# Token tower: patch embedding, two attention blocks, two mixture-of-experts feed-forward layers

A Trainium2 kernel in raw Bass, and a series of changes to it. Each change is traced through the code, then its result is given.

After a setup block that loads constants and builds fixed tables, the kernel runs four blocks: patch embedding with latent attention, a first mixture-of-experts layer, a second attention, and a second mixture-of-experts layer. In each, Pool, ACT, DVE and PE loop over `NC` = 4 chunks with `Fori`, and `h` holds the running activations of all chunks in SBUF. SP streams weights through the two halves of `wstage`; ACT and DVE split them into a high and a low part, so that PE reaches full precision with `weave`. Inside a block, ordering between engines is by semaphores: a `Signal` turns chunk c and step k into the count `c * per + base + k`, and readers wait for that count. The helper `plain` places one extra semaphore instruction between a counted wait and the instruction that follows.

## The inputs

The reference program's inputs, by name, type and shape:

~~~text
x: float32 [32, 96, 96, 3]
L0_tok_W_proj: float32 [768, 192]
L0_tok_b_proj: float32 [192]
L0_tok_cls_token: float32 [1, 1, 192]
L0_tok_pos_embedding: float32 [37, 192]
L0_attn_basis_w: float32 [64, 192]
L0_attn_core: float32 [64, 64]
L0_attn_head_residual: float32 [12, 64, 64]
L0_attn_value_w: float32 [192, 192]
L0_attn_value_b: float32 [192]
L0_ffn_w1: float32 [192, 96]
L0_ffn_b1: float32 [96]
L0_ffn_w2: float32 [96, 8]
L0_ffn_b2: float32 [8]
L0_ffn_down_w: float32 [8, 192, 256]
L0_ffn_down_b: float32 [8, 256]
L0_ffn_up_w: float32 [8, 256, 192]
L0_ffn_gamma: float32 [192]
L0_ffn_beta: float32 [192]
L1_attn_w_qkv: float32 [192, 768]
L1_attn_temp: float32 [12, 1]
L1_attn_w_out: float32 [768, 192]
L1_attn_b_out: float32 [192]
L1_ffn_router_w: float32 [192, 8]
L1_ffn_w_gate: float32 [8, 192, 192]
L1_ffn_w_up: float32 [8, 192, 192]
L1_ffn_w_down: float32 [8, 192, 192]
L1_ffn_ws_gate: float32 [192, 768]
L1_ffn_ws_up: float32 [192, 768]
L1_ffn_ws_down: float32 [768, 192]
L1_ffn_sg_w: float32 [192, 1]
L1_ffn_sg_b: float32 [1]
~~~

## The kernel

This version passes the check below. Parts that the changes do not touch are left out, as marked.

~~~python
from contextlib import ExitStack
import concourse.bass as bass
from concourse import mybir
F32 = mybir.dt.float32
F32R = mybir.dt.float32r
U32 = mybir.dt.uint32
ALU = mybir.AluOpType
ACT = mybir.ActivationFunctionType
X = mybir.AxisListType.X
D = 192
DR = D - 128
NI, NTOK = 32, 37
NC, NP = 4, 4
RT = 2 * NTOK
NT = NP * RT
IMG = 2 * NP
KP = 6
NH, HD, RK = 12, 16, 64
NG, GH = 4, 3
VR = GH * NTOK
E0, T0 = 8, 16
T1R, T1 = 12, 18
QJ = 6
EPS = 1e-5
SELW = 64
C_ID, C_II = 0, 128
C_B = C_II + DR
C_SB = C_B + QJ * NH
C_VM = C_SB + QJ * 128
C_MAB = C_VM + GH
C_IOTA = C_MAB + 2
C_ALL = C_IOTA + E0
NSEL = (E0 + T1R + 1) * 128
SZ_TOK = KP * D
SZ_DN0, SZ_UP0 = T0 * 128, T0 * D
SZ_W1 = 96
SZ_GU = 2 * T1 * 128
SZ_DN1 = T1 * D
SZ_QKV = QJ * 128
SZ_WO = QJ * D
SZ_RT = 10
WST = 1024
class Signal:
    def __init__(self, take, name, per=1):
        self.take, self.name, self.per, self.held, self.base = take, name, per, None, 0
    @property
    def sem(self):
        if self.held is None:
            self.held = self.take(self.name)
        return self.held
    def at(self, c, k):
        return c * self.per + (self.base + k)
    def later(self, chunks):
        s = Signal(lambda _: self.sem, self.name, self.per)
        s.base = chunks * self.per
        return s
def tower(nc, a):
    with ExitStack() as ctx:
        body(nc, a, ctx)
def body(nc, a, ctx):
    def sb(name, shape, dt=F32):
        return ctx.enter_context(nc.sbuf_tensor(name, shape, dt))
    def sem(name):
        return ctx.enter_context(nc.semaphore(name))
    def sig(name, per=1):
        return Signal(sem, name, per)
    banks = ctx.enter_context(nc.psum_tensor("banks", [128, 8, 512], F32))
    const = sb("const", [128, C_ALL])
    selr = sb("selr", [SELW, NSEL], F32R)
    ident = const[:, C_ID:C_ID + 128]
    h = sb("h", [RT, NC * NP, D])
    xn = sb("xn", [RT, NP, D + DR])
    stats = sb("stats", [RT, NP, 6])
    mv = sb("mv", [RT, NP, 2])
    rstd = sb("rstd", [RT, NP])
# ... lines 76 to 94 left out
    zl = sb("zl", [128, 2, NT], F32R)
    gT = sb("gT", [SELW, NT], F32R)
    gx = sb("gx", [RT, NP, SELW])
    rt = sb("rt", [RT, 8, NP, 10])
    ri = sb("ri", [RT, NP, 8], U32)
    def kparts(t, base, n):
        return [t[:, base + i * n:base + (i + 1) * n] for i in range(4)]
    def weave(eng, out, parts, cs, mov, start, stop):
        H, L, RH, RL = parts
        mh, ml, mr = mov
        seq = [(H, mh), (L, mh), (RH, mr), (RL, mr), (H, ml)]
        for i, (w, m) in enumerate(seq):
            ins = eng.matmul(out, w[:, cs], m, start=start and i == 0, stop=stop and i == len(seq) - 1)
        return ins
    dma_w = [sem("stage0_loaded"), sem("stage1_loaded")]
    hi_done, lo_done = sem("weights_high_done"), sem("weights_low_done")
    const_in = sem("const_in")
    class Piece:
        def __init__(self, src, n, high, low):
            self.src, self.n, self.high, self.low = src, n, high, low
    def pieces_of(src, n, tensor, base_h, base_l):
        out = []
        for o in range(0, n, WST):
            m = min(WST, n - o)
            out.append(Piece(src[:, o:o + m], m, tensor[:, base_h + o:base_h + o + m],
                             tensor[:, base_l + o:base_l + o + m]))
        return out
    def rem_piece(src, nt, tensor, base):
        v = tensor[:, base:base + nt * 128].rearrange("p (t s f) -> p t s f", s=2, f=DR)
        m = WST // DR
        return [Piece(src[:, o * DR:min(o + m, nt) * DR], (min(o + m, nt) - o) * DR,
                      v[:, o:min(o + m, nt), 0, :], v[:, o:min(o + m, nt), 1, :]) for o in range(0, nt, m)]
    up0_main = 4 * SZ_DN0
# ... lines 128 to 156 left out
    for ps in order:
        first.append(n)
        n += len(ps)
    def load_pieces(eng, ps, n0):
        for i, p in enumerate(ps):
            n = n0 + i
            if n >= 2:
                eng.wait_ge(hi_done, n - 1)
                eng.wait_ge(lo_done, n - 1)
            eng.dma_start(wstage[:, n % 2, 0:p.n], p.src).then_inc(dma_w[n % 2], 16)
    def stage_like(n, p):
        v = wstage[:, n % 2, 0:p.n]
        return v.rearrange("p (t f) -> p t f", f=DR) if len(p.high.shape) == 3 else v
    def split_high(eng, ps, n0):
        for i, p in enumerate(ps):
            n = n0 + i
            eng.wait_ge(dma_w[n % 2], 16 * (n // 2 + 1))
            eng.activation(p.high, stage_like(n, p), ACT.Copy).then_inc(hi_done, 1)
    def split_low(eng, ps, n0):
        for i, p in enumerate(ps):
            n = n0 + i
            eng.wait_ge(hi_done, n + 1)
            eng.tensor_tensor(p.low, stage_like(n, p), p.high.bitcast(F32), ALU.subtract).then_inc(lo_done, 1)
    ROWS = ["pos", "bproj", "vb", "gamma", "beta", "bout"]
    row = {n: rows[:, i, :] for i, n in enumerate(ROWS)}
# ... lines 182 to 189 left out
    cfix = sem("rows_base_in")
    setup = sem("setup_vec")
    setup_pool = sem("setup_pool")
    selr_done = sem("selectors_rounded")
    with nc.Block() as block:
        @block.sync
        def _(sp):
            sp.dma_start(const[:], a["const"]).then_inc(const_in, 16)
            sp.dma_start(hrt[0:64], a["hrt"]).then_inc(const_in, 16)
            sp.dma_start(hrt[64:128], a["hrt"]).then_inc(const_in, 16)
            sp.dma_start(coret[0:64], a["coret"]).then_inc(const_in, 16)
            sp.dma_start(coret[64:128], a["coret"]).then_inc(const_in, 16)
            sp.dma_start(work[0:SELW, 2500:2500 + NSEL], a["sel"]).then_inc(const_in, 16)
            sp.dma_start(cols[:], a["cols"]).then_inc(const_in, 16)
            sp.dma_start(w2s[:], a["w_w2"]).then_inc(const_in, 16)
            sp.dma_start(tempc[:], a["temp"]).then_inc(const_in, 16)
            sp.dma_start(rows[0:NTOK, 0, :], a["pos"]).then_inc(const_in, 16)
            sp.dma_start(rows[NTOK:RT, 0, :], a["pos"]).then_inc(const_in, 16)
            for i, n in ((2, "vb"), (3, "gamma"), (4, "beta"), (5, "bout")):
                sp.dma_start(rows[:, i, :], a[n].partition_broadcast(RT)).then_inc(const_in, 16)
            sp.dma_start(b2r[:], a["b2"].partition_broadcast(RT)).then_inc(const_in, 16)
            sp.dma_start(sgb[:], a["sgb"].partition_broadcast(RT)).then_inc(const_in, 16)
            sp.dma_start(rows[:, 1, :], a["bproj"].partition_broadcast(RT)).then_inc(cfix, 16)
            sp.wait_ge(cfix, 16)
            sp.dma_start(rows[0:1, 1, :], a["cls"]).then_inc(const_in, 16)
            sp.dma_start(rows[NTOK:NTOK + 1, 1, :], a["cls"]).then_inc(const_in, 16)
        NCONST = 16 * 19
        @block.vector
        def _(dve):
            dve.memset(mbd, 0.0).then_inc(setup, 1)
            dve.memset(mhalf[:], -0.5).then_inc(setup, 1)
            dve.memset(gx[:], 0.0).then_inc(setup, 1)
            dve.wait_ge(const_in, NCONST)
            dve.tensor_reduce(hmean, hrt.rearrange("p h r -> p r h"), X, ALU.add).then_inc(setup, 1)
            dve.wait_ge(setup, 4)
            dve.tensor_tensor(ctmp, coret, hmean, ALU.subtract).then_inc(setup, 1)
            dve.wait_ge(setup, 5)
            dve.tensor_scalar(ctmp, ctmp, 1.0 / NH, None, ALU.mult).then_inc(setup, 1)
            dve.wait_ge(setup, 6)
            dve.tensor_tensor(hrt, hrt, ctmp.unsqueeze(1).to_broadcast([128, NH, RK]), ALU.add).then_inc(setup, 1)
            dve.wait_ge(setup, 7)
            for i in range(2):
                s = slice(64 * i, 64 * i + 64)
                dve.tensor_scalar(mbd[s, :, s], hrt[s], RK ** -0.5, None, ALU.mult).then_inc(setup, 1)
            dve.tensor_tensor(row["pos"], row["pos"], row["bproj"], ALU.add).then_inc(setup, 1)
            dve.tensor_copy(selr[:], work[0:SELW, 2500:2500 + NSEL]).then_inc(selr_done, 1)
        @block.gpsimd
        def _(pool):
            pool.memset(gT[:].bitcast(F32), 0.0).then_inc(setup_pool, 1)
    def hc(c, p=None):
        if p is None:
            return h[:, bass.ds(c * NP, NP), :]
        return h[:, c * NP + p, :] if isinstance(c, int) else h[:, bass.ds(c * NP + p, 1), :].rearrange("a b d -> a (b d)")
    def prep_signals(tag):
        return dict(st=sig(tag + "_stats", NP), tw=sig(tag + "_normed_twice", 1), mv=sig(tag + "_meanvar", NP), ve=sig(tag + "_vareps", 1),
                    rs=sig(tag + "_rstd", 1), xn=sig(tag + "_normed", NP), tf=sig(tag + "_turned", 2),
                    xh=sig(tag + "_xh", 1), xl=sig(tag + "_xl", 1), rh=sig(tag + "_xr_high", 1),
                    rl=sig(tag + "_xr_low", 1))
    def plain(eng):
        eng.sem_inc(wait_taken, 1)
    wait_taken = sem("wait_taken")
    PREP = prep_signals("norm")
    def new_prep(block_no):
        return {k: s.later(NC * block_no) for k, s in PREP.items()}
    def prep_dve(dve, s, c, h_ready, xn_free, split=True):
        for p in range(NP):
            dve.bn_stats(stats[:, p, :], hc(c, p)).then_inc(s["st"].sem, 1)
        for p in range(NP):
            dve.wait_ge(s["st"].sem, s["st"].at(c, p + 1))
            plain(dve)
            dve.bn_aggr(mv[:, p, :], stats[:, p, :]).then_inc(s["mv"].sem, 1)
        dve.wait_ge(s["mv"].sem, s["mv"].at(c, NP))
        dve.tensor_scalar(rstd[:], mv[:, :, 1], EPS, None, ALU.add).then_inc(s["ve"].sem, 1)
        dve.wait_ge(s["rs"].sem, s["rs"].at(c, 1))
        for p in range(NP):
            dve.tensor_scalar(xn[:, p, 0:D], hc(c, p), mv[:, p, 0:1], rstd[:, p:p + 1],
                              ALU.subtract, ALU.mult).then_inc(s["xn"].sem, 1)
    def prep_pool(pool, s, c):
        pool.wait_ge(s["ve"].sem, s["ve"].at(c, 1))
        pool.tensor_tensor(rstd[:], rstd[:], mhalf[:], ALU.pow).then_inc(s["rs"].sem, 1)
# ... lines 270 to 278 left out
    def halves(v):
        return v.rearrange("q (p s n) -> q s p n", p=NP, s=2)
    def prep_split_act(act, s, c, b0, b1, by_half=False):
        f = halves if by_half else (lambda v: v)
        g = (lambda v: v.rearrange("q (s p n) -> q s p n", p=NP, s=2)) if by_half else (lambda v: v)
        act.wait_ge(s["xn"].sem, s["xn"].at(c, NP))
        act.activation(xn[:, :, D:D + DR], xn[:, :, 128:D], ACT.Copy).then_inc(s["tw"].sem, 1)
# ... lines 286 to 289 left out
    def prep_split_dve(dve, s, c, b0, b1, by_half=False):
        f = halves if by_half else (lambda v: v)
        g = (lambda v: v.rearrange("q (s p n) -> q s p n", p=NP, s=2)) if by_half else (lambda v: v)
        dve.wait_ge(s["xh"].sem, s["xh"].at(c, 1))
        dve.tensor_tensor(g(xl[:]), f(banks[:, b0, 0:NT]), g(xh[:].bitcast(F32)), ALU.subtract).then_inc(s["xl"].sem, 1)
        dve.wait_ge(s["rh"].sem, s["rh"].at(c, 1))
        dve.tensor_tensor(g(xr[64:128]), f(banks[64:128, b1, 0:NT]), g(xr[64:128].bitcast(F32)),
                          ALU.subtract).then_inc(s["rl"].sem, 1)
# ... lines 298 to 317 left out
    xrep = big[:, bo + 2 * KP * NT:bo + 2 * KP * NT + 3 * IMG * VR].rearrange("q (k i m) -> q k i m", k=3, i=IMG)
    def repeat(eng, k, src):
        v = src[:].bitcast(F32).rearrange("q (i n) -> q i n", i=IMG).unsqueeze(2).to_broadcast([128, IMG, GH, NTOK])
        return v, xrep[:, k].rearrange("q i (r n) -> q i r n", r=GH)
    rep_done = [sig(n + "_repeated") for n in ("xh", "xl", "xr")]
    P1 = new_prep(0)
    x_in, x_hi, x_lo = sem("patches_in"), sig("patches_high"), sig("patches_low")
    tok_done, h0_done = sig("tok_done", 2), sig("tok_added", 2)
    lat_done, lat_ev = sig("latent_done"), sig("latent_out", 3)
    lbd_zero = sem("latent_blocks_zero")
    u_done, u_ev = sig("u_done", 4), sig("u_out", 4)
    s_done, mx_done, sub_done = sig("scores_done", NP), sig("score_max", NP), sig("scores_less_max", NP)
    e_done, sum_done, rec_done = sig("exp_done", NP), sig("prob_sum", NP), sig("prob_recip", NP)
    pt_done, pt_ev = sig("probs_turned", NP), sig("probs_turned_out", NP)
    v_done, v_ev = sig("values_done", NP), sig("values_out", NP)
    c_done, c_a, c_b, c_n, c_h = (sig("ctx_done", NP), sig("ctx_first_image", NP), sig("ctx_both", NP),
                                  sig("ctx_normed", NP), sig("ctx_added", NP))
    vb_done = sig("value_bias_added")
    with nc.Block() as block:
        @block.sync
        def _(sp):
            load_pieces(sp, order[0][:len(tok_p)], 0)
            load_pieces(sp, order[0][len(tok_p):], len(tok_p))
        @block.gpsimd
        def _(pool):
            with pool.Fori(0, NC) as c:
                pool.wait_ge(x_hi.sem, x_hi.at(c, 0))
                pool.wait_ge(x_lo.sem, x_lo.at(c, 0))
                pool.dma_start(xs, a["patches"][bass.ds(c * 128, 128), :]).then_inc(x_in, 16)
                prep_pool(pool, P1, c)
                pool.wait_ge(P1["xn"].sem, P1["xn"].at(c, NP))
                pool.tensor_tensor(hc(c), hc(c), row["vb"].unsqueeze(1).to_broadcast([RT, NP, D]),
                                   ALU.add).then_inc(vb_done.sem, 1)
                src, dst = repeat(pool, 2, xr)
                pool.wait_ge(P1["rh"].sem, P1["rh"].at(c, 1))
                pool.wait_ge(P1["rl"].sem, P1["rl"].at(c, 1))
                plain(pool)
                pool.tensor_copy(dst, src).then_inc(rep_done[2].sem, 1)
        @block.scalar
        def _(act):
            split_high(act, order[0], 0)
            with act.Fori(0, NC) as c:
                act.wait_ge(x_in, c * 16 + 16)
                act.wait_ge(tok_done.sem, tok_done.at(c, 0))
                act.activation(xsh, xs, ACT.Copy).then_inc(x_hi.sem, 1)
                act.wait_ge(u_done.sem, u_done.at(c, 0))
                prep_split_act(act, P1, c, 0, 1, True)
                src, dst = repeat(act, 0, xh)
                act.wait_ge(P1["xh"].sem, P1["xh"].at(c, 1))
                act.activation(dst, src, ACT.Copy).then_inc(rep_done[0].sem, 1)
                act.wait_ge(lat_done.sem, lat_done.at(c, 1))
                act.wait_ge(c_done.sem, c_done.at(c, 0))
                act.activation(lat, banks[:, 2, 0:148], ACT.Copy).then_inc(lat_ev.sem, 1)
                for i in range(2):
                    s = slice(64 * i, 64 * i + 64)
                    if i == 0:
                        act.wait_ge(lbd_zero, 1)
                    act.activation(lbd[s, :, NTOK * i:NTOK * (i + 1)],
                                   banks[s, 2, 0:148].rearrange("q (p n) -> q p n", p=NP),
                                   ACT.Copy).then_inc(lat_ev.sem, 1)
                for k in range(4):
                    act.wait_ge(u_done.sem, u_done.at(c, k + 1))
                    act.activation(uh[:, :, GH * k:GH * (k + 1), :],
                                   banks[:, 4 + k, 0:444].rearrange("q (h p n) -> q p h n", h=GH, p=NP),
                                   ACT.Copy).then_inc(u_ev.sem, 1)
                for p in range(NP):
                    act.wait_ge(sub_done.sem, sub_done.at(c, p + 1))
                    act.activation(sx[0:RT, p % 2], sx[0:RT, p % 2], ACT.Exp).then_inc(e_done.sem, 1)
                    act.wait_ge(pt_done.sem, pt_done.at(c, p + 1))
                    if p:
                        act.wait_ge(c_done.sem, c_done.at(c, p))
                    act.activation(pts[0:VR], banks[0:VR, 6, 0:NT].rearrange("q (g t) -> q g t", g=NG),
                                   ACT.Copy).then_inc(pt_ev.sem, 1)
                    act.wait_ge(c_done.sem, c_done.at(c, p + 1))
                    act.wait_ge(c_h.sem, c_h.at(c, p))
                    act.activation(uc[0:RT], banks[0:RT, 7, 0:D], ACT.Copy,
                                   scale=const[0:RT, C_MAB:C_MAB + 1]).then_inc(c_a.sem, 1)
        @block.vector
        def _(dve):
            dve.memset(lbd, 0.0).then_inc(lbd_zero, 1)
            split_low(dve, order[0], 0)
            with dve.Fori(0, NC) as c:
                dve.wait_ge(x_hi.sem, x_hi.at(c, 1))
                dve.tensor_tensor(xsl, xs, xsh.bitcast(F32), ALU.subtract).then_inc(x_lo.sem, 1)
                for i in range(2):
                    dve.wait_ge(tok_done.sem, tok_done.at(c, i + 1))
                    dve.tensor_tensor(h[:, bass.ds(c * NP + 2 * i, 2), :],
                                      banks[0:RT, i, 0:2 * D].rearrange("q (p f) -> q p f", p=2),
                                      row["pos"].unsqueeze(1).to_broadcast([RT, 2, D]),
                                      ALU.add).then_inc(h0_done.sem, 1)
                dve.wait_ge(h0_done.sem, h0_done.at(c, 2))
                plain(dve)
                prep_dve(dve, P1, c, None, None)
                prep_split_dve(dve, P1, c, 0, 1, True)
                src, dst = repeat(dve, 1, xl)
                dve.wait_ge(P1["xl"].sem, P1["xl"].at(c, 1))
                dve.tensor_copy(dst, src).then_inc(rep_done[1].sem, 1)
                def values(p):
                    dve.wait_ge(v_done.sem, v_done.at(c, p + 1))
                    if p:
                        dve.wait_ge(c_done.sem, c_done.at(c, p))
# ... lines 419 to 422 left out
                for p in range(NP):
                    S = banks[0:RT, 4 + p % 2, 0:444].rearrange("q (h m) -> q h m", h=NH)
# ... lines 425 to 446 left out
                    dve.tensor_tensor(hc(c, p), hc(c, p), uc[0:RT], ALU.add).then_inc(c_h.sem, 1)
        @block.tensor
        def _(pe):
            pe.wait_ge(lo_done, len(order[0]) if False else len(tok_p))
            with pe.Fori(0, NC) as c:
                pe.wait_ge(P1["xl"].sem, P1["xl"].at(c, 0))
                pe.wait_ge(P1["rl"].sem, P1["rl"].at(c, 0))
                for p in range(NP):
# ... lines 455 to 464 left out
                    if p % 2:
                        mm.then_inc(tok_done.sem, 1)
                pe.wait_ge(h0_done.sem, h0_done.at(c, 2))
                prep_pe(pe, P1, c, 0, 1)
# ... lines 469 to 478 left out
                for hd in range(NH):
                    mm = pe.matmul(banks[:, 4 + hd // GH, 148 * (hd % GH):148 * (hd % GH) + 148],
                                   mbd[:, hd, :], lat, start=True, stop=True)
                    if hd % GH == GH - 1:
                        mm.then_inc(u_done.sem, 1)
                def scores(p):
                    if p >= 2:
# ... lines 486 to 488 left out
                def values(p):
                    if p:
                        pe.wait_ge(v_ev.sem, v_ev.at(c, p))
                    for i in range(2):
                        rep = [xrep[:, k, NP * i + p, :] for k in range(3)]
                        H, L, RH, RL = vw
# ... lines 495 to 524 left out
    def gates_dve(dve, S, c, bank, first_layer):
# ... lines 526 to 531 left out
        def link(ins):
            count[0] += 1
            ins.then_inc(S["gv"].sem, 1)
            dve.wait_ge(S["gv"].sem, S["gv"].at(c, count[0]))
        def w8(v):
            return v.to_broadcast([RT, NP, 8])
        io = const[0:RT, C_IOTA:C_IOTA + 8].unsqueeze(1).to_broadcast([RT, NP, 8])
        lp = banks[0:RT, bank, 0:NP * 10].rearrange("q (p e) -> q p e", p=NP)
        dve.wait_ge(S["lg"].sem, S["lg"].at(c, 1))
        if first_layer:
            link(dve.tensor_tensor(lg, lp[:, :, 0:8], b2r[:].unsqueeze(1).to_broadcast([RT, NP, 8]), ALU.add))
        else:
            link(dve.tensor_copy(lg, lp[:, :, 0:8]))
            link(dve.tensor_scalar(one[4], lp[:, :, 8:9], sgb[:, 0:1], -1.0, ALU.add, ALU.mult))
        plain(dve)
        for p in range(NP):
            dve.max(tp[:, p, :], lg[:, p, :]).then_inc(S["gv"].sem, 1)
            count[0] += 1
        dve.wait_ge(S["gv"].sem, S["gv"].at(c, count[0]))
        plain(dve)
        for p in range(NP):
            dve.max_index(ri[:, p, :], tp[:, p, :], lg[:, p, :]).then_inc(S["gv"].sem, 1)
            count[0] += 1
        dve.tensor_tensor(ex, lg, w8(tp[:, :, 0:1]), ALU.subtract).then_inc(S["gs"].sem, 1)
        dve.wait_ge(S["gv"].sem, S["gv"].at(c, count[0]))
        link(dve.tensor_copy(idf, ri[:, :, 0:2]))
        link(dve.tensor_tensor(m0, io, w8(idf[:, :, 0:1]), ALU.is_equal))
        link(dve.tensor_tensor(m1, io, w8(idf[:, :, 1:2]), ALU.is_equal))
        link(dve.tensor_tensor(m0, m0, m1, ALU.add))
# ... lines 561 to 566 left out
        if first_layer:
            link(dve.tensor_scalar(one[2], one[2], 1e-8, None, ALU.add))
        link(dve.reciprocal(one[3], one[2]))
        if not first_layer:
            link(dve.tensor_scalar(one[4], one[4], 1.0, None, ALU.add))
            link(dve.reciprocal(one[5], one[4]))
            link(dve.tensor_scalar(one[4], one[5], -1.0, 1.0, ALU.mult, ALU.add))
            link(dve.tensor_tensor(one[3], one[3], one[4], ALU.mult))
        for i in range(2):
            dve.tensor_tensor(gx[:, :, 32 * i:32 * i + 8], pr, w8(one[3]), ALU.mult).then_inc(S["gx"].sem, 1)
            if not first_layer:
                dve.tensor_copy(gx[:, :, 32 * i + 8:32 * i + 9], one[5]).then_inc(S["gx"].sem, 1)
        assert count[0] == S["gv"].per, count[0]
    def gates_act(act, S, c, first_layer):
        act.wait_ge(S["gs"].sem, S["gs"].at(c, 1))
        if not first_layer:
            act.activation(rt[:, 7, :, 4:5], rt[:, 7, :, 4:5], ACT.Exp).then_inc(S["ga"].sem, 1)
            act.wait_ge(S["ga"].sem, S["ga"].at(c, 1))
        act.activation(rt[:, 1, :, 0:8], rt[:, 1, :, 0:8], ACT.Exp).then_inc(S["ge"].sem, 1)
    def gates_pe(pe, S, c, bank):
        pe.wait_ge(S["gx"].sem, S["gx"].at(c, S["gx"].per))
        plain(pe)
        for p in range(NP):
            mm = pe.transpose(banks[0:SELW, bank, RT * p:RT * p + RT], gx[:, p, :], ident[0:RT, 0:RT])
        mm.then_inc(S["gt"].sem, 1)
    def gates_out(dve, S, c, bank):
        dve.wait_ge(S["gt"].sem, S["gt"].at(c, 1))
        dve.tensor_copy(gT[:], banks[0:SELW, bank, 0:NT]).then_inc(S["gh"].sem, 1)
        dve.wait_ge(S["gh"].sem, S["gh"].at(c, 1))
        dve.tensor_tensor(gT[32:64], banks[32:64, bank, 0:NT], gT[32:64].bitcast(F32),
                          ALU.subtract).then_inc(S["gl"].sem, 1)
    def post_act(act, S, c):
        act.wait_ge(S["ac"].sem, S["ac"].at(c, 1))
        for i in range(2):
            act.activation(acc_sb[:, i, :], banks[:, i, 0:NT], ACT.Copy).then_inc(S["ae"].sem, 1)
# ... lines 602 to 611 left out
    def new_mix(tag, nt, gv, gxn):
        return dict(lg=sig(tag + "_logits"), gv=sig(tag + "_gate_steps", gv), gs=sig(tag + "_logits_less_max"),
                    ge=sig(tag + "_gate_exp"), ga=sig(tag + "_alpha_exp"), gx=sig(tag + "_gates", gxn),
                    gt=sig(tag + "_gates_turned"), gh=sig(tag + "_gates_high"), gl=sig(tag + "_gates_low"),
# ... lines 616 to 620 left out
    def down_pe(pe, S, c, t, nt, main_h, main_l, rem):
# ... lines 622 to 630 left out
        mm.then_inc(S["dn"].sem, 1)
        return mm
    MISC, GB = 7, 6
    P2 = new_prep(1)
    M0 = new_mix("ffn0", T0, 20, 2)
    r1_done, r1_act = sig("router_hidden"), sig("router_gelu")
    fst, fmv, fve, frs, fx, fg = (sig("out_stats", NP), sig("out_meanvar", NP), sig("out_vareps"), sig("out_rstd"),
                                  sig("out_normed", NP), sig("out_gamma"))
    fbeta = sig("beta_added")
    fadd = sig("moe_added", 2)
    fh = sig("ffn0_residual")
    with nc.Block() as block:
        @block.gpsimd
        def _(pool):
            with pool.Fori(0, NC) as c:
                prep_pool(pool, P2, c)
                pool.wait_ge(P2["xn"].sem, P2["xn"].at(c, NP))
                pool.tensor_tensor(hc(c), hc(c), row["beta"].unsqueeze(1).to_broadcast([RT, NP, D]),
                                   ALU.add).then_inc(fbeta.sem, 1)
                pool.wait_ge(fve.sem, fve.at(c, 1))
                pool.tensor_tensor(rstd[:], rstd[:], mhalf[:], ALU.pow).then_inc(frs.sem, 1)
        @block.scalar
        def _(act):
            with act.Fori(0, NC) as c:
                prep_split_act(act, P2, c, 2, 3)
                act.wait_ge(r1_done.sem, r1_done.at(c, 1))
                act.activation(g1, banks[0:96, MISC, 0:NT], ACT.Gelu, bias=cols[0:96, 16:17]).then_inc(r1_act.sem, 1)
                gates_act(act, M0, c, True)
                for t in range(T0):
                    act.wait_ge(M0["hd"].sem, M0["hd"].at(c, t + 1))
                    act.wait_ge(M0["g"].sem, M0["g"].at(c, max(t - 1, 0)))
                    act.activation(zbuf[:, t % 2], banks[:, 2 + t % 3, 0:NT], ACT.Gelu,
                                   bias=cols[:, t:t + 1]).then_inc(M0["z"].sem, 1)
                post_act(act, M0, c)
        @block.vector
        def _(dve):
            with dve.Fori(0, NC) as c:
                prep_dve(dve, P2, c, None, None)
                prep_split_dve(dve, P2, c, 2, 3)
                gates_dve(dve, M0, c, MISC, True)
                gates_out(dve, M0, c, MISC)
                for t in range(T0):
                    zz = t % 2
                    dve.wait_ge(M0["z"].sem, M0["z"].at(c, t + 1))
                    dve.wait_ge(M0["gb"].sem, M0["gb"].at(c, t + 1))
                    dve.tensor_tensor(zg[:, zz], zbuf[:, zz], banks[:, GB, 0:NT], ALU.mult).then_inc(M0["g"].sem, 1)
                    dve.wait_ge(M0["g"].sem, M0["g"].at(c, t + 1))
                    dve.wait_ge(M0["dn"].sem, M0["dn"].at(c, max(t - 1, 0)))
                    dve.tensor_copy(zh[:, zz], zg[:, zz]).then_inc(M0["zh"].sem, 1)
                    dve.wait_ge(M0["zh"].sem, M0["zh"].at(c, t + 1))
                    dve.tensor_tensor(zl[:, zz], zg[:, zz], zh[:, zz].bitcast(F32), ALU.subtract).then_inc(M0["zl"].sem, 1)
                for q in range(2):
                    dve.wait_ge(M0["po"].sem, M0["po"].at(c, q + 1))
                    dve.tensor_tensor(y0[:, 2 * q:2 * q + 2, :], banks[0:RT, 2 + q, 0:2 * D].rearrange("q (p f) -> q p f", p=2),
                                      xn[:, 2 * q:2 * q + 2, 0:D], ALU.add).then_inc(fadd.sem, 1)
                for p in range(NP):
                    dve.wait_ge(fadd.sem, fadd.at(c, p // 2 + 1))
                    dve.bn_stats(stats[:, p, :], y0[:, p, :]).then_inc(fst.sem, 1)
                for p in range(NP):
                    dve.wait_ge(fst.sem, fst.at(c, p + 1))
                    plain(dve)
                    dve.bn_aggr(mv[:, p, :], stats[:, p, :]).then_inc(fmv.sem, 1)
                dve.wait_ge(fmv.sem, fmv.at(c, NP))
                dve.tensor_scalar(rstd[:], mv[:, :, 1], EPS, None, ALU.add).then_inc(fve.sem, 1)
                dve.wait_ge(frs.sem, frs.at(c, 1))
                for p in range(NP):
                    dve.tensor_scalar(y0[:, p, :], y0[:, p, :], mv[:, p, 0:1], rstd[:, p:p + 1],
                                      ALU.subtract, ALU.mult).then_inc(fx.sem, 1)
                dve.wait_ge(fx.sem, fx.at(c, NP))
                dve.tensor_tensor(y0, y0, row["gamma"].unsqueeze(1).to_broadcast([RT, NP, D]), ALU.mult).then_inc(fg.sem, 1)
                dve.wait_ge(fg.sem, fg.at(c, 1))
                dve.wait_ge(fbeta.sem, fbeta.at(c, 1))
                dve.tensor_tensor(hc(c), hc(c), y0, ALU.add).then_inc(fh.sem, 1)
        @block.tensor
        def _(pe):
            w1 = kparts(small, 0, SZ_W1)
            dn = kparts(big, 0, SZ_DN0)
            um, ul = big[:, up0_main:up0_main + T0 * 128], big[:, up0_main + T0 * 128:up0_main + 2 * T0 * 128]
            ur = big[:, up0_rem:up0_rem + T0 * 128]
            with pe.Fori(0, NC) as c:
                prep_pe(pe, P2, c, 2, 3)
                prep_wait(pe, P2, c)
                mov = (xh[:], xl[:], xr[:])
                weave(pe, banks[0:96, MISC, 0:NT], w1, slice(0, 96), mov, True, True).then_inc(r1_done.sem, 1)
                def hidden(t):
                    if t >= 3:
                        pe.wait_ge(M0["z"].sem, M0["z"].at(c, t - 2))
                    weave(pe, banks[:, 2 + t % 3, 0:NT], dn, slice(128 * t, 128 * t + 128), mov,
                          True, True).then_inc(M0["hd"].sem, 1)
                hidden(0)
                hidden(1)
                pe.wait_ge(r1_act.sem, r1_act.at(c, 1))
                for p in range(NP):
                    mm = pe.matmul(banks[0:RT, MISC, 10 * p:10 * p + 8], g1[:, RT * p:RT * p + RT], w2s[:],
                                   start=True, stop=True)
                mm.then_inc(M0["lg"].sem, 1)
                gates_pe(pe, M0, c, MISC)
                pe.wait_ge(M0["gl"].sem, M0["gl"].at(c, 1))
                def spread(t):
                    e = t // 2
                    if t:
                        pe.wait_ge(M0["g"].sem, M0["g"].at(c, t))
                    pe.matmul(banks[:, GB, 0:NT], selr[:, 128 * e:128 * e + 128], gT[:],
                              start=True, stop=True).then_inc(M0["gb"].sem, 1)
                spread(0)
                for t in range(T0):
                    if t + 2 < T0:
                        hidden(t + 2)
                    mm = down_pe(pe, M0, c, t, T0, um, ul, ur)
                    if t + 1 < T0:
                        spread(t + 1)
                pe.wait_ge(M0["dn"].sem, M0["dn"].at(c, T0))
                pe.sem_inc(M0["ac"].sem, 1)
                post_pe(pe, M0, c, 2)
    P3 = new_prep(2)
# ... lines 746 to 760 left out
                                  sig("out_scaled", QJ))
    bo_done = sig("bout_added")
    att1_h = sig("att1_residual", 2)
    def img(v):
        return v.rearrange("q (i n) -> q i n", n=NTOK)
    n_lo0 = len(order[0])
    with nc.Block() as block:
        @block.sync
        def _(sp):
            load_pieces(sp, att1_p, first[2])
        @block.gpsimd
        def _(pool):
            with pool.Fori(0, NC) as c:
                prep_pool(pool, P3, c)
                pool.wait_ge(P3["xn"].sem, P3["xn"].at(c, NP))
                pool.tensor_tensor(hc(c), hc(c), row["bout"].unsqueeze(1).to_broadcast([RT, NP, D]),
                                   ALU.add).then_inc(bo_done.sem, 1)
        @block.scalar
        def _(act):
            split_high(act, att1_p, first[2])
            with act.Fori(0, NC) as c:
                prep_split_act(act, P3, c, 2, 3)
                for j in range(QJ):
                    act.wait_ge(w_done.sem, w_done.at(c, j + 1))
                    act.wait_ge(o_n.sem, o_n.at(c, 0))
                    act.activation(ws[:, j], banks[:, 2 + j % 2, 0:NT], ACT.Copy).then_inc(w_cp.sem, 1)
                    act.activation(sq[:, j], banks[:, 2 + j % 2, 0:NT], ACT.Square).then_inc(w_sq.sem, 1)
                act.wait_ge(l_done.sem, l_done.at(c, 1))
                act.activation(pq[:, 0:NT], banks[0:NH, 4, 0:NT], ACT.Copy, scale=tempc[:, 0:1]).then_inc(l_t.sem, 1)
                act.wait_ge(l_sub.sem, l_sub.at(c, 1))
                act.activation(pq[:, 0:NT], pq[:, 0:NT], ACT.Exp).then_inc(l_exp.sem, 1)
                post_act(act, S3, c)
        @block.vector
        def _(dve):
            split_low(dve, att1_p, first[2])
            with dve.Fori(0, NC) as c:
                prep_dve(dve, P3, c, None, None)
                prep_split_dve(dve, P3, c, 2, 3)
                for j in range(QJ):
                    dve.wait_ge(w_sq.sem, w_sq.at(c, j + 1))
                    dve.tensor_reduce(n2[:, j, :], img(sq[:, j]), X, ALU.add).then_inc(n_sum.sem, 1)
                dve.wait_ge(n_sum.sem, n_sum.at(c, QJ))
                dve.tensor_scalar(n2[:], n2[:], 1e-24, None, ALU.max).then_inc(n_max.sem, 1)
                dve.wait_ge(n_max.sem, n_max.at(c, 1))
                dve.reciprocal(n2[:], n2[:]).then_inc(n_rec.sem, 1)
# ... lines 806 to 810 left out
                def link(ins):
                    k[0] += 1
                    ins.then_inc(hv.sem, 1)
                    dve.wait_ge(hv.sem, hv.at(c, k[0]))
                def wide(v):
                    return v.unsqueeze(2).to_broadcast([NH, IMG, NTOK])
                dve.wait_ge(l_t.sem, l_t.at(c, 1))
                link(dve.tensor_reduce(hs[:, 0, :], img(pq[:, 0:NT]), X, ALU.max))
# ... lines 819 to 823 left out
                link(dve.tensor_reduce(hs[:, 1, :], img(pq[:, 0:NT]), X, ALU.add))
                link(dve.tensor_scalar(hs[:, 1, :], hs[:, 1, :], 1e-8, None, ALU.add))
                link(dve.reciprocal(pq[:, NT:NT + IMG], hs[:, 1, :]))
                for j in range(QJ):
# ... lines 828 to 852 left out
                for q in range(2):
                    dve.wait_ge(S3["po"].sem, S3["po"].at(c, q + 1))
                    hq = h[:, bass.ds(c * NP + 2 * q, 2), :]
                    dve.tensor_tensor(hq, hq, banks[0:RT, 2 + q, 0:2 * D].rearrange("q (p f) -> q p f", p=2),
                                      ALU.add).then_inc(att1_h.sem, 1)
        @block.tensor
        def _(pe):
            qk = kparts(mid, 0, SZ_QKV)
            wm, wl = mid[:, wo_main:wo_main + QJ * 128], mid[:, wo_main + QJ * 128:wo_main + 2 * QJ * 128]
            wr = mid[:, wo_rem:wo_rem + QJ * 128]
            pe.wait_ge(lo_done, first[3])
            with pe.Fori(0, NC) as c:
                prep_pe(pe, P3, c, 2, 3)
                prep_wait(pe, P3, c)
                mov = (xh[:], xl[:], xr[:])
                for j in range(QJ):
                    if j >= 2:
                        pe.wait_ge(w_sq.sem, w_sq.at(c, j - 1))
                    weave(pe, banks[:, 2 + j % 2, 0:NT], qk, slice(128 * j, 128 * j + 128), mov,
                          True, True).then_inc(w_done.sem, 1)
                for j in range(QJ):
                    pe.wait_ge(w_nrm.sem, w_nrm.at(c, j + 1))
                    mm = pe.matmul(banks[0:NH, 4, 0:NT], const[:, C_B + NH * j:C_B + NH * (j + 1)], wn[:, j],
                                   start=(j == 0), stop=(j == QJ - 1))
                mm.then_inc(l_done.sem, 1)
                pe.wait_ge(hv.sem, hv.at(c, 7))
                for j in range(QJ):
                    if j >= 2:
                        pe.wait_ge(d_st.sem, d_st.at(c, j - 1))
                    pe.matmul(banks[:, 4 + j % 2, 0:NT + IMG], const[0:NH, C_SB + 128 * j:C_SB + 128 * (j + 1)],
                              pq[:], start=True, stop=True).then_inc(pb_done.sem, 1)
                for j in range(QJ):
                    down_pe(pe, S3, c, j, QJ, wm, wl, wr)
                pe.wait_ge(S3["dn"].sem, S3["dn"].at(c, QJ))
                pe.sem_inc(S3["ac"].sem, 1)
                post_pe(pe, S3, c, 2)
    P4 = new_prep(3)
    M1 = new_mix("ffn1", T1, 24, 4)
    out_done = sem("stored")
    with nc.Block() as block:
        @block.sync
        def _(sp):
            load_pieces(sp, ffn1_p, first[3])
            for c in range(NC):
                sp.wait_ge(M1["ph"].sem, M1["ph"].at(c, 2))
                sp.dma_start(a["out"][c], h[:, c * NP:(c + 1) * NP, :]).then_inc(out_done, 16)
            sp.wait_ge(out_done, 16 * NC)
        @block.gpsimd
        def _(pool):
            with pool.Fori(0, NC) as c:
                prep_pool(pool, P4, c)
        @block.scalar
        def _(act):
            split_high(act, ffn1_p, first[3])
            with act.Fori(0, NC) as c:
                prep_split_act(act, P4, c, 2, 3)
                gates_act(act, M1, c, False)
                for t in range(T1):
                    act.wait_ge(M1["hd"].sem, M1["hd"].at(c, t + 1))
                    act.wait_ge(M1["u"].sem, M1["u"].at(c, max(t - 1, 0)))
                    act.activation(zbuf[:, t % 2], banks[:, 2 + t % 2, 0:NT], ACT.Silu).then_inc(M1["z"].sem, 1)
                post_act(act, M1, c)
        @block.vector
        def _(dve):
            split_low(dve, ffn1_p, first[3])
            with dve.Fori(0, NC) as c:
                prep_dve(dve, P4, c, None, None)
                prep_split_dve(dve, P4, c, 2, 3)
                gates_dve(dve, M1, c, MISC, False)
                gates_out(dve, M1, c, MISC)
                for t in range(T1):
                    zz = t % 2
                    dve.wait_ge(M1["z"].sem, M1["z"].at(c, t + 1))
                    dve.tensor_tensor(zg[:, zz], zbuf[:, zz], banks[:, 4 + zz, 0:NT], ALU.mult).then_inc(M1["u"].sem, 1)
                    dve.wait_ge(M1["u"].sem, M1["u"].at(c, t + 1))
                    dve.wait_ge(M1["gb"].sem, M1["gb"].at(c, t + 1))
                    dve.tensor_tensor(zg[:, zz], zg[:, zz], banks[:, GB, 0:NT], ALU.mult).then_inc(M1["g"].sem, 1)
                    dve.wait_ge(M1["g"].sem, M1["g"].at(c, t + 1))
                    dve.wait_ge(M1["dn"].sem, M1["dn"].at(c, max(t - 1, 0)))
                    dve.tensor_copy(zh[:, zz], zg[:, zz]).then_inc(M1["zh"].sem, 1)
                    dve.wait_ge(M1["zh"].sem, M1["zh"].at(c, t + 1))
                    dve.tensor_tensor(zl[:, zz], zg[:, zz], zh[:, zz].bitcast(F32), ALU.subtract).then_inc(M1["zl"].sem, 1)
                for q in range(2):
                    dve.wait_ge(M1["po"].sem, M1["po"].at(c, q + 1))
                    hq = h[:, bass.ds(c * NP + 2 * q, 2), :]
                    dve.tensor_tensor(hq, hq, banks[0:RT, 2 + q, 0:2 * D].rearrange("q (p f) -> q p f", p=2),
                                      ALU.add).then_inc(M1["ph"].sem, 1)
        @block.tensor
        def _(pe):
            gu = kparts(big, 0, SZ_GU)
# ... lines 943 to 946 left out
            with pe.Fori(0, NC) as c:
# ... lines 948 to 950 left out
                for p in range(NP):
                    t = slice(RT * p, RT * p + RT)
                    H, L, RH, RL = rw
# ... lines 954 to 967 left out
                def spread(t):
                    e = E0 + min(t, T1R)
                    if t:
                        pe.wait_ge(M1["g"].sem, M1["g"].at(c, t))
                    pe.matmul(banks[:, GB, 0:NT], selr[:, 128 * e:128 * e + 128], gT[:],
                              start=True, stop=True).then_inc(M1["gb"].sem, 1)
                spread(0)
# ... lines 975 to 983 left out
def constants(np):
    c = np.zeros((128, C_ALL), np.float32)
    c[:, C_ID:C_ID + 128] = np.eye(128)
    c[:, C_II:C_II + DR] = np.tile(np.eye(DR), (2, 1))
# ... lines 988 to 1004 left out
def kernel(**inputs):
# ... lines 1006 to 1010 left out
    def twice(w):
        return cat([w, w], 0)
# ... lines 1013 to 1015 left out
    def tiles(w):
        return w.reshape(-1, 128, w.shape[1]).transpose(1, 0, 2)
# ... lines 1018 to 1053 left out
    for name, v in arrays.items():
        v = np.ascontiguousarray(v)
        fed["in_" + name] = v
        a[name] = nc.dram_tensor("in_" + name, v.shape, F32, kind="ExternalInput").ap()
    a["out"] = nc.dram_tensor("out_0", (NC, RT, NP, D), F32, kind="ExternalOutput").ap()
# ... lines 1059 to 1063 left out
~~~

## The check

Each version is built for the chip and then run in the instruction-level simulator with its race detector on. The run must end, and the outputs must be finite and agree with the reference within bounds. A version can fail by a data race (a PSUM bank conflict among them), a semaphore race, a deadlock, NaN or inf, wrong values, a read of memory that it has not written, or a refusal by the build. The simulator fills memory that was never written with NaN and refuses most reads of bytes that still belong to an earlier tile.

## Change 1, to the kernel above

~~~diff
--- before.py
+++ after.py
@@ -246,8 +246,7 @@
                     xh=sig(tag + "_xh", 1), xl=sig(tag + "_xl", 1), rh=sig(tag + "_xr_high", 1),
                     rl=sig(tag + "_xr_low", 1))
     def plain(eng):
-        eng.sem_inc(wait_taken, 1)
-    wait_taken = sem("wait_taken")
+        eng.wait_ge(setup, 1)
     PREP = prep_signals("norm")
     def new_prep(block_no):
         return {k: s.later(NC * block_no) for k, s in PREP.items()}
@@ -255,8 +254,8 @@
         for p in range(NP):
             dve.bn_stats(stats[:, p, :], hc(c, p)).then_inc(s["st"].sem, 1)
         for p in range(NP):
+            plain(dve)
             dve.wait_ge(s["st"].sem, s["st"].at(c, p + 1))
-            plain(dve)
             dve.bn_aggr(mv[:, p, :], stats[:, p, :]).then_inc(s["mv"].sem, 1)
         dve.wait_ge(s["mv"].sem, s["mv"].at(c, NP))
         dve.tensor_scalar(rstd[:], mv[:, :, 1], EPS, None, ALU.add).then_inc(s["ve"].sem, 1)
@@ -350,8 +349,8 @@
                                    ALU.add).then_inc(vb_done.sem, 1)
                 src, dst = repeat(pool, 2, xr)
                 pool.wait_ge(P1["rh"].sem, P1["rh"].at(c, 1))
+                plain(pool)
                 pool.wait_ge(P1["rl"].sem, P1["rl"].at(c, 1))
-                plain(pool)
                 pool.tensor_copy(dst, src).then_inc(rep_done[2].sem, 1)
         @block.scalar
         def _(act):
@@ -584,8 +583,8 @@
             act.wait_ge(S["ga"].sem, S["ga"].at(c, 1))
         act.activation(rt[:, 1, :, 0:8], rt[:, 1, :, 0:8], ACT.Exp).then_inc(S["ge"].sem, 1)
     def gates_pe(pe, S, c, bank):
+        plain(pe)
         pe.wait_ge(S["gx"].sem, S["gx"].at(c, S["gx"].per))
-        plain(pe)
         for p in range(NP):
             mm = pe.transpose(banks[0:SELW, bank, RT * p:RT * p + RT], gx[:, p, :], ident[0:RT, 0:RT])
         mm.then_inc(S["gt"].sem, 1)
@@ -687,8 +686,8 @@
                     dve.wait_ge(fadd.sem, fadd.at(c, p // 2 + 1))
                     dve.bn_stats(stats[:, p, :], y0[:, p, :]).then_inc(fst.sem, 1)
                 for p in range(NP):
+                    plain(dve)
                     dve.wait_ge(fst.sem, fst.at(c, p + 1))
-                    plain(dve)
                     dve.bn_aggr(mv[:, p, :], stats[:, p, :]).then_inc(fmv.sem, 1)
                 dve.wait_ge(fmv.sem, fmv.at(c, NP))
                 dve.tensor_scalar(rstd[:], mv[:, :, 1], EPS, None, ALU.add).then_inc(fve.sem, 1)
~~~

`plain` now waits for `setup` to reach 1 instead of incrementing `wait_taken`, which is removed, and in four places the call moves ahead of the counted wait it used to follow. Two things are to be checked: whether `setup` has reached 1 and stays there wherever `plain` runs, and whether the counted waits still hold `bn_aggr`, `pool.tensor_copy` and `pe.transpose` until their inputs are written.

The setup block's DVE stream opens with `dve.memset(mbd, 0.0).then_inc(setup, 1)`, with no wait in front, and nine more DVE instructions there add 1 each, so `setup` climbs from 0 to 10. `plain` asks for 1, and `wait_ge` takes nothing off a count. DVE comes to its first `plain` past its own `dve.wait_ge(setup, 7)`; Pool and PE need only that unguarded memset. The wait is met on all three engines and stays met in every trip.

Two waits swapped on one engine both remain ahead of the instruction. `bn_aggr` for piece p needs `st` at 4c+p+1 in the first normalisation; the Trainium skill's page "PSUM — Partial Sum Buffer" gives VectorE a strict FIFO queue, so that count means `bn_stats` p is done. `pool.tensor_copy` needs `rl` at c+1, which DVE adds with its write of `xr`, itself behind the `rh` wait. `pe.transpose` needs `gx` at 2 or 4 per chunk, one for each gate write closing `gates_dve`. Each reader stays behind its writers.

Verdict: it passes the check.

Result: the version passed the check.

## Change 2, on top of change 1

~~~diff
--- before.py
+++ after.py
@@ -40,9 +40,14 @@
 SZ_WO = QJ * D
 SZ_RT = 10
 WST = 1024
+STARTS_AT_ONE = {
+    "att1_down_done", "ctx_added", "ctx_done", "ffn0_down_done", "ffn0_times_gate", "ffn1_down_done",
+    "ffn1_times_up", "norm_xl", "norm_xr_low", "out_scaled", "patches_high", "patches_low",
+    "probs_turned", "tok_done", "u_done",
+}
 class Signal:
-    def __init__(self, take, name, per=1):
-        self.take, self.name, self.per, self.held, self.base = take, name, per, None, 0
+    def __init__(self, take, name, per=1, base=0):
+        self.take, self.name, self.per, self.held, self.base = take, name, per, None, base
     @property
     def sem(self):
         if self.held is None:
@@ -51,9 +56,7 @@
     def at(self, c, k):
         return c * self.per + (self.base + k)
     def later(self, chunks):
-        s = Signal(lambda _: self.sem, self.name, self.per)
-        s.base = chunks * self.per
-        return s
+        return Signal(lambda _: self.sem, self.name, self.per, self.base + chunks * self.per)
 def tower(nc, a):
     with ExitStack() as ctx:
         body(nc, a, ctx)
@@ -63,7 +66,14 @@
     def sem(name):
         return ctx.enter_context(nc.semaphore(name))
     def sig(name, per=1):
-        return Signal(sem, name, per)
+        s = Signal(sem, name, per, int(name in STARTS_AT_ONE))
+        if s.base:
+            ones.append(s)
+        return s
+    ones = []
+    def start_at_one(sp):
+        while ones:
+            sp.sem_inc(ones.pop().sem, 1)
     banks = ctx.enter_context(nc.psum_tensor("banks", [128, 8, 512], F32))
     const = sb("const", [128, C_ALL])
     selr = sb("selr", [SELW, NSEL], F32R)
@@ -254,8 +264,8 @@
         for p in range(NP):
             dve.bn_stats(stats[:, p, :], hc(c, p)).then_inc(s["st"].sem, 1)
         for p in range(NP):
+            dve.wait_ge(s["st"].sem, s["st"].at(c, p + 1))
             plain(dve)
-            dve.wait_ge(s["st"].sem, s["st"].at(c, p + 1))
             dve.bn_aggr(mv[:, p, :], stats[:, p, :]).then_inc(s["mv"].sem, 1)
         dve.wait_ge(s["mv"].sem, s["mv"].at(c, NP))
         dve.tensor_scalar(rstd[:], mv[:, :, 1], EPS, None, ALU.add).then_inc(s["ve"].sem, 1)
@@ -335,6 +345,7 @@
     with nc.Block() as block:
         @block.sync
         def _(sp):
+            start_at_one(sp)
             load_pieces(sp, order[0][:len(tok_p)], 0)
             load_pieces(sp, order[0][len(tok_p):], len(tok_p))
         @block.gpsimd
@@ -349,8 +360,8 @@
                                    ALU.add).then_inc(vb_done.sem, 1)
                 src, dst = repeat(pool, 2, xr)
                 pool.wait_ge(P1["rh"].sem, P1["rh"].at(c, 1))
+                pool.wait_ge(P1["rl"].sem, P1["rl"].at(c, 1))
                 plain(pool)
-                pool.wait_ge(P1["rl"].sem, P1["rl"].at(c, 1))
                 pool.tensor_copy(dst, src).then_inc(rep_done[2].sem, 1)
         @block.scalar
         def _(act):
@@ -583,8 +594,8 @@
             act.wait_ge(S["ga"].sem, S["ga"].at(c, 1))
         act.activation(rt[:, 1, :, 0:8], rt[:, 1, :, 0:8], ACT.Exp).then_inc(S["ge"].sem, 1)
     def gates_pe(pe, S, c, bank):
+        pe.wait_ge(S["gx"].sem, S["gx"].at(c, S["gx"].per))
         plain(pe)
-        pe.wait_ge(S["gx"].sem, S["gx"].at(c, S["gx"].per))
         for p in range(NP):
             mm = pe.transpose(banks[0:SELW, bank, RT * p:RT * p + RT], gx[:, p, :], ident[0:RT, 0:RT])
         mm.then_inc(S["gt"].sem, 1)
@@ -639,6 +650,9 @@
     fadd = sig("moe_added", 2)
     fh = sig("ffn0_residual")
     with nc.Block() as block:
+        @block.sync
+        def _(sp):
+            start_at_one(sp)
         @block.gpsimd
         def _(pool):
             with pool.Fori(0, NC) as c:
@@ -686,8 +700,8 @@
                     dve.wait_ge(fadd.sem, fadd.at(c, p // 2 + 1))
                     dve.bn_stats(stats[:, p, :], y0[:, p, :]).then_inc(fst.sem, 1)
                 for p in range(NP):
+                    dve.wait_ge(fst.sem, fst.at(c, p + 1))
                     plain(dve)
-                    dve.wait_ge(fst.sem, fst.at(c, p + 1))
                     dve.bn_aggr(mv[:, p, :], stats[:, p, :]).then_inc(fmv.sem, 1)
                 dve.wait_ge(fmv.sem, fmv.at(c, NP))
                 dve.tensor_scalar(rstd[:], mv[:, :, 1], EPS, None, ALU.add).then_inc(fve.sem, 1)
@@ -766,6 +780,7 @@
     with nc.Block() as block:
         @block.sync
         def _(sp):
+            start_at_one(sp)
             load_pieces(sp, att1_p, first[2])
         @block.gpsimd
         def _(pool):
@@ -891,6 +906,7 @@
     with nc.Block() as block:
         @block.sync
         def _(sp):
+            start_at_one(sp)
             load_pieces(sp, ffn1_p, first[3])
             for c in range(NC):
                 sp.wait_ge(M1["ph"].sem, M1["ph"].at(c, 2))
~~~

Fifteen named signals now count from one, SP adds the first increment at each block's start, and `plain` again follows its counted wait in four functions. Two things are to be checked: whether every wait on a `STARTS_AT_ONE` semaphore, also through `later`, counts SP's single increment and passes only after the work it guards, and whether `bn_aggr` and `pe.transpose` stay behind the counted wait preceding `plain`.

`at` returns `c * self.per + (self.base + k)`, so a name in `STARTS_AT_ONE` has each such count raised by 1. `sig` enters the signal in `ones` once; `start_at_one` pops it and emits one `sp.sem_inc` for it; the call stands first in SP's stream in all four loop blocks. `later` adds to `self.base` without entering `ones`: `xl` of `P1` to `P4` has bases 1, 5, 9 and 13, against SP's one increment and DVE's four per block. A count v+1, with 1 from SP, still needs v from the working engine. A wait at step 0 puts SP's first: for `x_hi`, Pool waits for 1, its DMA then brings `x_in` to 16, and only then does ACT add to `x_hi`. `norm_xl`, entered first, is popped last, and PE opens its first loop with a wait for it.

`norm_stats`, `out_stats` and the `_gates` names are outside the set. `bn_aggr` p in `prep_dve` still follows a wait for `bn_stats` p, and `pe.transpose` a wait for all 2 or 4 gate writes. `plain`, now second, asks `setup` for 1, which DVE's setup already supplied. Both waits precede the reader in its engine's stream, so both hold it.

Verdict: it passes the check.

Result: the version passed the check.

## Change 3, on top of change 1

~~~diff
--- before.py
+++ after.py
@@ -235,7 +235,7 @@
             dve.tensor_copy(selr[:], work[0:SELW, 2500:2500 + NSEL]).then_inc(selr_done, 1)
         @block.gpsimd
         def _(pool):
-            pool.memset(gT[:].bitcast(F32), 0.0).then_inc(setup_pool, 1)
+            pool.memset(gT[:].bitcast(F32), 0.0).then_inc(setup, 1)
     def hc(c, p=None):
         if p is None:
             return h[:, bass.ds(c * NP, NP), :]
@@ -245,8 +245,6 @@
                     rs=sig(tag + "_rstd", 1), xn=sig(tag + "_normed", NP), tf=sig(tag + "_turned", 2),
                     xh=sig(tag + "_xh", 1), xl=sig(tag + "_xl", 1), rh=sig(tag + "_xr_high", 1),
                     rl=sig(tag + "_xr_low", 1))
-    def plain(eng):
-        eng.wait_ge(setup, 1)
     PREP = prep_signals("norm")
     def new_prep(block_no):
         return {k: s.later(NC * block_no) for k, s in PREP.items()}
@@ -254,7 +252,6 @@
         for p in range(NP):
             dve.bn_stats(stats[:, p, :], hc(c, p)).then_inc(s["st"].sem, 1)
         for p in range(NP):
-            plain(dve)
             dve.wait_ge(s["st"].sem, s["st"].at(c, p + 1))
             dve.bn_aggr(mv[:, p, :], stats[:, p, :]).then_inc(s["mv"].sem, 1)
         dve.wait_ge(s["mv"].sem, s["mv"].at(c, NP))
@@ -349,7 +346,6 @@
                                    ALU.add).then_inc(vb_done.sem, 1)
                 src, dst = repeat(pool, 2, xr)
                 pool.wait_ge(P1["rh"].sem, P1["rh"].at(c, 1))
-                plain(pool)
                 pool.wait_ge(P1["rl"].sem, P1["rl"].at(c, 1))
                 pool.tensor_copy(dst, src).then_inc(rep_done[2].sem, 1)
         @block.scalar
@@ -405,7 +401,6 @@
                                       row["pos"].unsqueeze(1).to_broadcast([RT, 2, D]),
                                       ALU.add).then_inc(h0_done.sem, 1)
                 dve.wait_ge(h0_done.sem, h0_done.at(c, 2))
-                plain(dve)
                 prep_dve(dve, P1, c, None, None)
                 prep_split_dve(dve, P1, c, 0, 1, True)
                 src, dst = repeat(dve, 1, xl)
@@ -542,12 +537,10 @@
         else:
             link(dve.tensor_copy(lg, lp[:, :, 0:8]))
             link(dve.tensor_scalar(one[4], lp[:, :, 8:9], sgb[:, 0:1], -1.0, ALU.add, ALU.mult))
-        plain(dve)
         for p in range(NP):
             dve.max(tp[:, p, :], lg[:, p, :]).then_inc(S["gv"].sem, 1)
             count[0] += 1
         dve.wait_ge(S["gv"].sem, S["gv"].at(c, count[0]))
-        plain(dve)
         for p in range(NP):
             dve.max_index(ri[:, p, :], tp[:, p, :], lg[:, p, :]).then_inc(S["gv"].sem, 1)
             count[0] += 1
@@ -583,7 +576,6 @@
             act.wait_ge(S["ga"].sem, S["ga"].at(c, 1))
         act.activation(rt[:, 1, :, 0:8], rt[:, 1, :, 0:8], ACT.Exp).then_inc(S["ge"].sem, 1)
     def gates_pe(pe, S, c, bank):
-        plain(pe)
         pe.wait_ge(S["gx"].sem, S["gx"].at(c, S["gx"].per))
         for p in range(NP):
             mm = pe.transpose(banks[0:SELW, bank, RT * p:RT * p + RT], gx[:, p, :], ident[0:RT, 0:RT])
@@ -686,7 +678,6 @@
                     dve.wait_ge(fadd.sem, fadd.at(c, p // 2 + 1))
                     dve.bn_stats(stats[:, p, :], y0[:, p, :]).then_inc(fst.sem, 1)
                 for p in range(NP):
-                    plain(dve)
                     dve.wait_ge(fst.sem, fst.at(c, p + 1))
                     dve.bn_aggr(mv[:, p, :], stats[:, p, :]).then_inc(fmv.sem, 1)
                 dve.wait_ge(fmv.sem, fmv.at(c, NP))
~~~

The helper `plain` and all its calls are removed, and the Pool `memset` of `gT` now increments `setup` instead of `setup_pool`. Two things are to be checked: whether each `dve.wait_ge(setup, n)` can pass only after the DVE writes to `hmean`, `ctmp` and `hrt` that it guards, and whether `bn_stats`, `bn_aggr`, `max_index` and `pe.transpose` are correctly held by the counted waits now directly before them.

In DVE's setup stream the three memsets bring `setup` to 3 and the `tensor_reduce` into `hmean` brings it to 4; `dve.wait_ge(setup, 4)` has to hold the `tensor_tensor` that reads `hmean` until then. Pool's memset of `gT` has no wait in front of it and now adds 1 to the same semaphore. Three memsets and Pool's memset already make 4. DVE passes `const_in`, starts the `tensor_reduce`, finds 4 and goes on to read `hmean` while the reduce is in flight.

If Pool is late, the same wait passes after the reduce instead; nothing orders the two. The Trainium skill's page "VectorE: DVE Perf Modes" says the drain between VectorE instructions does not make a same-engine read-after-write safe. The waits for 5, 6 and 7 are one short in the same way, for `ctmp` twice and for `hrt`.

At the second place `h0_done` at 2c+2 counts both adds into `h`, `st` at 4c+p+1 counts `bn_stats` p, and `gv` and `gx` count their writes, so those waits hold without `plain`. The wait for 4 does not.

Verdict: it fails with a semaphore race.

Result: the version failed with a semaphore race.

~~~text
SemaphoreRace: DVE (I-81) waits for semaphore $106 setup_vec >= 4, which can be met by Pool (I-93) (incremented it to 1), DVE (I-75) (incremented it to 2), DVE (I-76) (incremented it to 3), DVE (I-77) (incremented it to 4) and also by DVE (I-75) (incremented it to 2), DVE (I-76) (incremented it to 3), DVE (I-77) (incremented it to 4), DVE (I-79) (incremented it to 5): on hardware the wait may pass after either.
~~~
